# A change to a kernel

A Trainium2 kernel in raw Bass. Each change is traced through the code before it is run; then its result is given, and at the end why.

## The inputs

The reference program's inputs, by name, type and shape:

~~~text
x: float32 [16, 128, 128]
ctx_1024: float32 [16, 128, 128]
L0_attn_gamma1: float32 [128]
L0_attn_beta1: float32 [128]
L0_attn_wq: float32 [128, 16, 8]
L0_attn_wk: float32 [128, 16, 8]
L0_attn_wv: float32 [128, 16, 8]
L0_attn_wo: float32 [16, 8, 128]
L0_attn_w1: float32 [128, 512]
L0_attn_b1: float32 [512]
L0_attn_w2: float32 [512, 128]
L0_attn_b2: float32 [128]
L0_xattn_q_w: float32 [128, 128]
L0_xattn_q_b: float32 [128]
L0_xattn_kv_w: float32 [256, 128]
L0_xattn_kv_b: float32 [256]
L0_xattn_qn_w: float32 [8]
L0_xattn_qn_b: float32 [8]
L0_xattn_kn_w: float32 [8]
L0_xattn_kn_b: float32 [8]
L0_xattn_out_w: float32 [128, 128]
L0_xattn_out_b: float32 [128]
L0_ffn_W1: float32 [8, 128, 512]
L0_ffn_b1: float32 [8, 512]
L0_ffn_W2: float32 [8, 512, 128]
L0_ffn_b2: float32 [8, 128]
~~~

## The kernel

This version passes the check below. Parts that the changes do not touch are left out, as marked.

~~~python
from contextlib import ExitStack
import numpy as np
import concourse.bass as bass
from concourse import mybir
F32 = mybir.dt.float32
BF16 = mybir.dt.bfloat16
I32 = mybir.dt.int32
U32 = mybir.dt.uint32
ALU = mybir.AluOpType
ACT = mybir.ActivationFunctionType
AX = mybir.AxisListType
P = 128
B = 16
H = 16
HD = 8
GB = 4
G = B // GB
W = GB * P
NTOK = B * P
NF = 4
NE = 8
SLOTS = B + NE - 1
BLOCK = 3
REGION = NTOK + BLOCK * P
BLOCKS = NTOK // (BLOCK * P) + NE
ROW = P + 4
STAB = 0.001
LN_EXP = "natural_log_exp_and_others"
NO_TOKEN = 65536.0
TERMS_K = (0, 0, 0, 1, 1, 2)
TERMS_Q = (0, 1, 2, 0, 1, 0)
KROWS = HD * len(TERMS_K)
LEAD = 12
RING = 4
TILE = 32
PAIR = 3 * (HD + 1)
HALF = 64
CONSTS = ("ident", "center", "mean8", "same_head", "rotate", "cos", "sin", "lower", "ones", "row0")
XS_SEMS = 5
SMALL = 224
def block_sem(n):
    return n * XS_SEMS // BLOCKS
# ... lines 43 to 69 left out
def decoder_layer(nc, x, ctx_in, attn_w, w1, w2, col_params, row_params, xw, eW1, eb1, eW2, eb2, consts, ones_row,
                  out):
    packed_scr = [nc.dram_tensor(f"{n}_packed_scratch", (2, HD, len(TERMS_K), HD, NTOK), BF16).ap() for n in "kq"]
    sorted_scr = nc.dram_tensor("sorted_scratch", (NE * REGION, ROW), F32).ap()
    out_rows = out.rearrange("b s e -> (b s) e")
    with ExitStack() as ctx:
        def sb(name, shape, dt=F32):
            return ctx.enter_context(nc.sbuf_tensor(name, shape, dt))
        def sem(name):
            return ctx.enter_context(nc.semaphore(name))
        X = sb("X", [P, NTOK])
        N = sb("N", [P, NTOK])
        LNT = sb("LNT", [P, NTOK])
        QP = sb("QP", [P, NTOK])
        KP = sb("KP", [P, NTOK])
        V = sb("V", [P, NTOK])
        ADD = sb("ADD", [P, NTOK])
        CTX = sb("CTX", [P, NTOK])
        KVS = sb("KVS", [P, B, P + H])
        PART = sb("PART", [P, 2, 3, W], BF16)
        QPK = sb("QPK", [P, H // 2, NTOK], BF16)
        KPK = sb("KPK", [P, H // 2, NTOK], BF16)
# ... lines 92 to 95 left out
        KN = ew1_f[:, 0:NTOK]
        KQ = ew1_f[:, NTOK:2 * NTOK]
        KS = ew2_f[:, 0:NTOK]
        VA = [sb("VA", [P, B // 2 * H // 2 * PAIR + TILE]), ew2_f[:, NTOK:NTOK + B // 2 * H // 2 * PAIR + TILE]]
        VAUG = [t[:, 0:B // 2 * H // 2 * PAIR].rearrange("p (b i d) -> p b i d", b=B // 2, i=H // 2) for t in VA]
        OT = V[:, 0:W].rearrange("p (r w) -> p r w", r=2)
        EXPS = CTX[:, :].rearrange("p (r w) -> p r w", r=4)
        qpk_f = QPK[:, :, :].rearrange("p i t -> p (i t)").bitcast(F32)
        kpk_f = KPK[:, :, :].rearrange("p i t -> p (i t)").bitcast(F32)
        CTXT = qpk_f[:, 4096:6144]
        HT = [qpk_f.rearrange("p (c w) -> p c w", c=NF)[:, :, NTOK // 8:NTOK // 8 + W],
              KVS[:, :, :].rearrange("p b e -> p (b e)")[:, 0:NF * W].rearrange("p (c w) -> p c w", c=NF)]
        X2 = KVS[:, :, 0:ROW]
        XS = kpk_f[:, 0:BLOCK * BLOCKS * ROW].rearrange("p (s r) -> p s r", r=ROW)
        XST = qpk_f[:, 0:BLOCK * BLOCKS * P]
        HE = kpk_f[:, BLOCK * BLOCKS * ROW:BLOCK * BLOCKS * ROW + 2 * NF * P].rearrange("p (c t) -> p c t", c=2 * NF)
        C = sb("C", [P, len(CONSTS) * P + SMALL])
        K = {n: C[:, i * P:(i + 1) * P] for i, n in enumerate(CONSTS)}
# ... lines 114 to 119 left out
        WA = sb("WA", [P, 4, P])
        WQ, WK, WV, WO = (WA[:, n, :] for n in range(4))
        W1 = sb("W1", [P, NF * P])
        W2 = sb("W2", [P, NF, P])
        XW = sb("XW", [P, 4, P])
        XWT = sb("XWT", [P, 4, P])
        cols = sb("cols", [P, 18])
        GAMMA, BETA, QB, KB, QNW, QNB, KNW, KNB = (cols[:, i:i + 1] for i in range(8))
        QBC, KBC = cols[:, 16:17], cols[:, 17:18]
# ... lines 129 to 137 left out
        RD = sb("RD", [P, B, H])
        M = sb("M", [P, RING, H])
        NEGM = sb("NEGM", [H, RING, P], BF16)
# ... lines 141 to 143 left out
        OH = sb("OH", [P, B, NE])
        CUM = sb("CUM", [P, B + 1, NE])
# ... lines 146 to 156 left out
        XBS = ADD[:, 0:P]
        RES = ADD[:, P:3 * P].rearrange("p (a e) -> p a e", a=2)
        OUTN = ADD[:, 3 * P:4 * P]
# ... lines 160 to 163 left out
        ps = ctx.enter_context(nc.psum_tensor("ps", [P, 8, W], F32))
        def cs(g):
            return slice(g * W, (g + 1) * W)
        def blk(t, b):
            return t[:, b * P:(b + 1) * P]
        def rows_of(t, g):
            return t[:, cs(g)].rearrange("p (b e) -> p b e", b=GB)
        def bank_rows(bank):
            return ps[:, bank, :].rearrange("p (b e) -> p b e", b=GB)
        def head_bank(t, g):
            return ((1, 1, 2, 3)[g] if t else (6 if g < G - 1 else 0))
        def var_bank(t, g):
            return (0, 0, 4, 5)[g] if t else (7 if g < G - 1 else 1)
        def x1_bank(g):
            return (0, 0, 4, 5)[g]
        def rot_bank(g):
            return (1, 6, 4, 6)[g]
        SQ = (KQ, QP); RS = (KS, KP); NORMED = (KN, V)
# ... lines 182 to 214 left out
        s_n8 = [sem("s_n8_k"), sem("s_n8_q")]
        s_aff = [sem("s_aff_k"), sem("s_aff_q")]
        s_hi = [sem("s_hi_k"), sem("s_hi_q")]
        s_r1 = [sem("s_r1_k"), sem("s_r1_q")]
        s_mid = [sem("s_mid_k"), sem("s_mid_q")]
        s_lo = [sem("s_lo_k"), sem("s_lo_q")]
        s_scr = [[sem(f"s_scr_{n}{i}") for i in range(2)] for n in "kq"]
        s_pack = [[sem(f"s_pack_k{g}") for g in range(G)], [sem(f"s_pack_q{g}") for g in range(G)]]
        s_qc = sem("s_qc"); s_rot = sem("s_rot"); s_t1 = sem("s_t1"); s_t2 = sem("s_t2"); s_qh = sem("s_qh")
        s_sm = sem("s_sm"); s_max = sem("s_max")
        s_mT = sem("s_mT"); s_negm = sem("s_negm")
        s_mrow = [sem(f"s_mrow{n}") for n in range(RING)]
        s_sc = sem("s_sc"); s_exp = sem("s_exp"); s_pv = sem("s_pv")
        s_otc = sem("s_otc"); s_otT = sem("s_otT")
        s_rd2 = sem("s_rd2"); s_on = sem("s_on")
        s_oT = sem("s_oT"); s_oTs = sem("s_oTs"); s_pr = sem("s_pr"); s_y2 = sem("s_y2"); s_x2 = sem("s_x2")
        s_x2id = sem("s_x2id")
        s_rt = sem("s_rt"); s_rt_pool = sem("s_rt_pool")
        s_oh = sem("s_oh"); s_rank = sem("s_rank")
        s_ranked = sem("s_ranked"); s_pos = sem("s_pos"); s_free = sem("s_free"); s_cnt = sem("s_cnt")
        s_fillm = sem("s_fillm"); s_sort = sem("s_sort"); s_pad = sem("s_pad"); s_rows = sem("s_rows"); s_xs = [sem(f"s_xs{n}") for n in range(XS_SEMS)]
        s_xsT = sem("s_xsT"); s_xst = sem("s_xst")
        s_eb2 = sem("s_eb2")
        s_h = sem("s_h"); s_ha = sem("s_ha"); s_hb = sem("s_hb"); s_ye = sem("s_ye")
        s_xb = sem("s_xb"); s_res = sem("s_res"); s_est = sem("s_est"); s_emv = sem("s_emv")
        s_elv = sem("s_elv"); s_ers = sem("s_ers"); s_outn = sem("s_outn")
        s_next = sem("s_next"); s_out = sem("s_out")
        def registers(values, engine, low, high):
            return nc.values_load_multi_w_load_instructions(
                values, engines=[engine], min_val=low, max_val=high)[1]
        def first_slots(engine):
            return registers(cnti[0:1, 1, :], engine, 0, SLOTS)
        def places(engine):
            return registers(shifti[0:1, :], engine, 0, BLOCK * BLOCKS - SLOTS)
        block = ctx.enter_context(nc.Block())
        @block.sync
        def _(sp):
# ... lines 252 to 266 left out
            def write_parts(t, g):
                for n in range(3):
                    sp.wait_ge((s_hi, s_mid, s_lo)[n][t], g + 1)
                    for m in [m for m, part in enumerate((TERMS_K, TERMS_Q)[t]) if part == n]:
                        sp.dma_start(packed_scr[t][:, :, m, :, cs(g)].rearrange("r d i s -> (r d) i s"), PART[:, g % 2, n, :]).then_inc(s_scr[t][g % 2], 16)
            def read_packed(t, g):
                sp.wait_ge(s_scr[t][g % 2], 16 * len(TERMS_K) * (g // 2 + 1))
                if t == 1 and g == 1:
                    sp.wait_ge(s_f2, 3)
                for r in range(2):
                    sp.dma_start((KPK, QPK)[t][HALF * r:HALF * r + KROWS, :, cs(g)],
                                 packed_scr[t][r].rearrange("d m i s -> (d m) i s")[:, :, cs(g)]).then_inc(s_pack[t][g], 16)
# ... lines 279 to 305 left out
            sp.wait_ge(s_pad, 16 * NE)
            sp.wait_ge(s_sc, 4 * B)
            for n in range(BLOCKS):
                sp.dma_start(XS[:, BLOCK * n:BLOCK * (n + 1), :],
                             sorted_scr[bass.ds(row[n], BLOCK * P), :].rearrange("(s p) r -> p s r", p=P)).then_inc(s_xs[block_sem(n)], 16)
        @block.tensor
        def _(pe):
            mm = nc.tensor.matmul
            def transposes(bank, src, g, done, k=GB):
                for j in range(k):
                    last = nc.tensor.transpose(ps[:, bank, j * P:(j + 1) * P], blk(src, g * GB + j), K["ident"])
                last.then_inc(done, 1)
            def keep_clock(n):
                for _ in range(n):
                    mm(ps[:, 7, 0:P], K["ident"], K["ident"], start=True, stop=True)
            pe.wait_ge(ld_mats, 16)
            def rows_to_features(n, g):
                pe.wait_ge(s_norm[n], g + 1)
                if g >= 2:
                    pe.wait_ge(s_lnT[n], g - 1)
                transposes(g % 2, N, g, s_nT[n])
            def qkv(g):
# ... lines 328 to 336 left out
                for i in range(2):
                    for j in range(GB):
                        last = mm(ps[:, 4 + 2 * (g % 2) + i, j * P:(j + 1) * P],
                                  blk(LNT, g * GB + j), (WK, WV)[i], start=True, stop=True)
                    last.then_inc(s_kv, 1)
            for g in range(G + 1):
# ... lines 343 to 359 left out
            def keys(g):
                pe.wait_ge(s_cTs, g + 1)
                if 1 <= g < G - 1:
                    pe.wait_ge(s_n8[0], g)
                    pe.wait_ge(s_lv[0], g)
                mm(ps[:, head_bank(0, g), :], XWT[:, 1, :], CTXT[:, cs(g)], start=True, stop=True).then_inc(s_kc, 1)
                for j in range(GB):
                    last = mm(ps[:, var_bank(0, g), j * P:(j + 1) * P], blk(CTXT, g * GB + j), XWT[:, 2, :],
                              start=True, stop=True)
                last.then_inc(s_v2, 1)
            def variances(t, g):
                pe.wait_ge(s_sq[t], g + 1)
                if t == 0:
                    pe.wait_ge(s_vaug, g + 1)
                mm(ps[:, var_bank(t, g), :], K["mean8"], SQ[t][:, cs(g)], start=True, stop=True).then_inc(s_var[t], 1)
            pe.wait_ge(ld_const, 16)
            for g in range(G):
# ... lines 377 to 383 left out
                for j in range(GB):
                    b = g * GB + j
                    mm(ps[:, g % 2, j * P:(j + 1) * P], blk(KP, b), blk(V, b), start=True, stop=True)
                    last = mm(ps[:, 2 + g % 2, j:j + 1], blk(KP, b), K["ones"][:, 0:1], start=True, stop=True)
                last.then_inc(s_kvs, 1)
                if g == 0:
# ... lines 390 to 428 left out
            def ffn1(g):
                pe.wait_ge(s_lnT[1], g + 1)
                for c in range(NF):
                    if g >= 1:
                        pe.wait_ge(s_g1, NF * (g - 1) + c + 1)
                    elif c == 2:
                        pe.wait_ge(s_n8[0], G - 1)
                        pe.wait_ge(s_lv[0], G - 1)
                    mm(ps[:, 4 + c, :], W1[:, c * P:(c + 1) * P], LNT[:, cs(g)], start=True, stop=True).then_inc(s_f1, 1)
                    if g == 0 and c == 0:
                        variances(0, G - 1)
            def x1_T(g):
                pe.wait_ge(s_norm[2], g + 1)
                if g >= 2:
                    pe.wait_ge(s_g1, NF * G)
                transposes(x1_bank(g), N, g, s_nT[2])
            def queries(g):
                pe.wait_ge(s_lnT[2], g + 1)
                if g >= 2:
                    pe.wait_ge(s_g2, g + 1)
                mm(ps[:, head_bank(1, g), :], XWT[:, 0, :], LNT[:, cs(g)], start=True, stop=True).then_inc(s_qc, 1)
            def rotate(g):
                pe.wait_ge(s_aff[1], g + 1)
                if g == 1:
                    pe.wait_ge(s_g1, NF * G)
                if g == 2:
                    pe.wait_ge(s_lv[1], 3)
                if g == 3:
                    pe.wait_ge(s_t2, 2)
                mm(ps[:, rot_bank(g), :], K["rotate"], V[:, cs(g)], start=True, stop=True).then_inc(s_rot, 1)
            def ffn2(g):
# ... lines 460 to 464 left out
                for j in range(GB):
# ... lines 466 to 468 left out
                    last = mm(o, K["row0"], rows[:, 0, :], start=False, stop=True)
                    if j == 1 and g == 1:
                        queries(0)
                    if j == 1 and g == 2:
                        pe.wait_ge(s_t2, 1)
                        queries(1)
                    if j == 2 and g == 3:
                        rotate(1)
                last.then_inc(s_f2, 1)
# ... lines 478 to 497 left out
            def unit(u):
                b, r = divmod(u, 4)
                return b, r % 2, r // 2
            def max_unit(u):
                b, r = divmod(u, 4)
                return b, 1 - r % 2, r // 2
            def wait_for_max(u):
                b = u // 4
                if u % (4 * GB) == 0:
                    pe.wait_ge(s_pack[0][b // GB], 32)
                    pe.wait_ge(s_pack[1][b // GB], 32)
                if u == 0:
                    pe.wait_ge(s_lv[1], 2)
                if u == 1:
                    pe.wait_ge(s_sq[1], 2)
                if u >= 2:
                    pe.wait_ge(s_max, u - 1)
            def score_for_max(u, j):
                b, par, half = max_unit(u)
                t = slice(b * P, (b + 1) * P)
                last = mm(ps[:, u % 2, j * P:(j + 1) * P], QPK[HALF * par:HALF * par + KROWS, 4 * half + j, t],
                          KPK[HALF * par:HALF * par + KROWS, 4 * half + j, t], start=True, stop=True)
                if j == 3:
                    last.then_inc(s_sm, 1)
            def scores_for_max(u):
                wait_for_max(u)
                wait_for_max(u + 1)
                for j in range(4):
                    score_for_max(u, j)
                    score_for_max(u + 1, j)
            def max_T(b):
                pe.wait_ge(s_max, 4 * (b + 1))
                if b >= 1:
                    pe.wait_ge(s_negm, b)
                nc.tensor.transpose(ps[0:H, 7, 0:P], M[:, b % RING, :], K["ident"]).then_inc(s_mT, 1)
            def scores(u, m):
# ... lines 534 to 546 left out
                for j in range(4):
                    last = mm(ps[:, 2 + u % 2, j * P:(j + 1) * P], KPK[HALF * par:HALF * par + KROWS + 1, 4 * half + j, t],
                              QPK[HALF * par:HALF * par + KROWS + 1, 4 * half + j, t], start=True, stop=True)
                    if j == 3:
                        last.then_inc(s_sc, 1)
                    if m < 4 * B:
                        score_for_max(m, j)
            def times_v(u):
                b, par, half = unit(u)
                pe.wait_ge(s_exp, u + 1)
                if u % 4 == 0 and b >= 2:
                    pe.wait_ge(s_otc, b - 1)
                if u == 0:
                    pe.wait_ge(s_lv[1], G)
                if u == 4:
                    pe.wait_ge(s_t2, G)
                if u == 0:
                    pe.wait_ge(s_vaug, G)
                for j in range(4):
                    c = (b % 8 * 8 + 4 * half + j) * PAIR + par * (HD + 1)
                    last = mm(ps[TILE * j:TILE * (j + 1), 5 + b % 2, half * P:(half + 1) * P], VA[b // 8][:, c:c + TILE],
                              EXPS[:, u % 4, j * P:(j + 1) * P], start=(par == 0), stop=(par == 1))
                last.then_inc(s_pv, 1)
            def results_T(b):
                pe.wait_ge(s_otc, b + 1)
                if b == 0:
                    pe.wait_ge(s_t2, 3)
                if b >= 1:
                    pe.wait_ge(s_on, b)
                if b >= GB and b % GB == 0:
                    pe.wait_ge(s_oTs, b // GB)
                if b > GB and b % GB == 1:
                    pe.wait_ge(s_y, G + b // GB)
                for j in range(2):
                    last = nc.tensor.transpose(ps[:, 4, j * P:(j + 1) * P], OT[:, b % 2, j * P:(j + 1) * P], K["ident"])
                last.then_inc(s_otT, 1)
            def rows_T(g):
                pe.wait_ge(s_on, GB * (g + 1))
                transposes(4, KP, g, s_oT)
            def ranks(g):
                pe.wait_ge(s_oh, g + 1)
                b = slice(g * GB, (g + 1) * GB)
                o = ps[:, 7, 0:GB * NE]
                mm(o, K["lower"], OH[:, b, :].rearrange("p b e -> p (b e)"), start=True, stop=False)
                last = mm(o, K["ones"], CUM[:, b, :].rearrange("p b e -> p (b e)"), start=False, stop=True)
                if g == G - 1:
                    last = mm(ps[:, 7, GB * NE:(GB + 1) * NE], K["ones"], CUM[:, B, :], start=True, stop=True)
                last.then_inc(s_rank, 1)
            def project(g):
                pe.wait_ge(s_oTs, g + 1)
                pe.wait_ge(s_on, min(GB * (g + 1) + 1, B))
                for j in range(GB):
                    last = mm(ps[:, 4, j * P:(j + 1) * P], blk(QP, g * GB + j), XWT[:, 3, :], start=True, stop=True)
                last.then_inc(s_pr, 1)
            pe.wait_ge(s_g1, NF * G)
            x1_T(2)
# ... lines 603 to 617 left out
            scores_for_max(8)
            pe.wait_ge(s_negm, 1)
            keep_clock(3)
            max_T(1)
            scores_for_max(10)
            pe.wait_ge(s_negm, 2)
            keep_clock(4)
            rotate(2)
            for u in range(4 * B):
                b, r = divmod(u, 4)
                scores(u, u + LEAD)
                if u >= 2:
                    times_v(u - 2)
                if u == 1:
                    rotate(3)
                if r == 0 and b >= 2:
                    results_T(b - 2)
                if r == 1 and b + 2 < B:
                    if b > 2 * GB and b % GB == 2:
                        pe.wait_ge(s_ranked, b // GB - 1)
                    max_T(b + 2)
                if r == 2 and b > GB and b % GB == 1:
                    rows_T(b // GB - 1)
                if r == 2 and b > GB and b % GB == 2:
                    project(b // GB - 1)
                if r == 3 and b > 2 * GB and b % GB == 1:
                    pe.wait_ge(s_negm, min(b + 3, B))
                    ranks(b // GB - 2)
            times_v(4 * B - 2)
            times_v(4 * B - 1)
            results_T(B - 2)
            results_T(B - 1)
            rows_T(G - 1)
            project(G - 1)
            pe.wait_ge(s_negm, B)
            ranks(G - 2)
            pe.wait_ge(s_ranked, G - 1)
            ranks(G - 1)
            pe.wait_ge(s_cnt, 1)
            reg = first_slots(mybir.EngineType.PE)
            shift = places(mybir.EngineType.PE)
            pe.wait_ge(s_max, 4 * B)
            pe.wait_ge(s_sort, 16 * B)
            keep_clock(10)
            for n in range(BLOCKS):
                if n == 0 or block_sem(n) != block_sem(n - 1):
                    pe.wait_ge(s_xs[block_sem(n)], 16 * sum(block_sem(m) == block_sem(n) for m in range(BLOCKS)))
                if n >= 2:
                    pe.wait_ge(s_xst, n - 1)
                for j in range(BLOCK):
# ... lines 668 to 673 left out
            for h in range(NE):
                with pe.Fori(reg[h], reg[h + 1]) as t:
# ... lines 676 to 682 left out
                    for c in range(2 * NF):
                        e = (h + c // NF) % NE
                        if c % 2 == 0:
                            pe.wait_ge(s_ha if c < NF else s_hb, t * 2 + c % NF // 2 + 1)
                        last = mm(ps[:, 4, 0:P], HE[:, c, :], EW2[:, e, c % NF, :], start=(c == 0), stop=(c == 2 * NF - 1))
                    last.then_inc(s_ye, 1)
        @block.scalar
        def _(act):
            A = nc.scalar.activation
            def inv_std(n, g, eps):
                act.wait_ge(s_mv[n], g + 1)
                b = slice(g * GB, (g + 1) * GB)
                A(lnv[:, n, b], mv[:, n, b, 1], ACT.Ln, bias=eps).then_inc(s_lnv[n], 1)
                act.wait_ge(s_lnv[n], g + 1)
                A(rstd[:, n, b], lnv[:, n, b], ACT.Exp, scale=-0.5).then_inc(s_rstd[n], 1)
# ... lines 698 to 700 left out
            def affine_T(n, g):
                act.wait_ge(s_nT[n], g + 1)
                A(LNT[:, cs(g)], ps[:, g % 2, :], ACT.Identity, bias=BETA, scale=GAMMA).then_inc(s_lnT[n], 1)
            def square(t, g, done_mm, bias):
                act.wait_ge(done_mm, g + 1)
                if t == 1:
                    A(V[:, cs(g)], ps[:, head_bank(t, g), :], ACT.Identity, bias=bias)
                A(SQ[t][:, cs(g)], ps[:, head_bank(t, g), :], ACT.Square, bias=bias).then_inc(s_sq[t], 1)
            def head_inv_std(t, g):
                act.wait_ge(s_var[t], g + 1)
                A(RS[t][:, cs(g)], ps[:, var_bank(t, g), :], ACT.Ln, bias=1e-6).then_inc(s_lv[t], 1)
                act.wait_ge(s_lv[t], g + 1)
                A(RS[t][:, cs(g)], RS[t][:, cs(g)], ACT.Exp, scale=-0.5).then_inc(s_rs[t], 1)
            def high_part(t, g):
                act.wait_ge((s_aff[0], s_qh)[t], g + 1)
                if g >= 2:
                    act.wait_ge(s_scr[t][g % 2], 16 * len(TERMS_K) * (g // 2))
                if t == 1 and g < 2:
                    act.wait_ge(s_scr[0][g % 2], 16 * len(TERMS_K) * (G // 2))
                nc.scalar.copy(PART[:, g % 2, 0, :], (KN, ADD)[t][:, cs(g)]).then_inc(s_hi[t], 1)
            def middle_part(t, g):
                act.wait_ge(s_r1[t], g + 1)
                nc.scalar.copy(PART[:, g % 2, 1, :], (KQ, KP)[t][:, cs(g)]).then_inc(s_mid[t], 1)
            def parts(t, g):
                high_part(t, g)
                middle_part(t, g)
            def copy_x1T(g):
                act.wait_ge(s_nT[2], g + 1)
                nc.scalar.copy(LNT[:, cs(g)], ps[:, x1_bank(g), :]).then_inc(s_lnT[2], 1)
            act.wait_ge(ld_small, 16)
            def copy_v(g):
                act.wait_ge(s_kv, 2 * g + 2)
                nc.scalar.copy(V[:, cs(g)], ps[:, 5 + 2 * (g % 2), :]).then_inc(s_v, 1)
# ... lines 734 to 765 left out
            for g in range(G + 1):
# ... lines 767 to 773 left out
                if g < G:
                    for c in range(NF):
                        act.wait_ge(s_f1, NF * g + c + 1)
                        if g >= 2 and c == 0:
                            act.wait_ge(s_f2, g - 1)
                        A(HT[g % 2][:, c, :], ps[:, 4 + c, :], ACT.Gelu, bias=B1C[:, c:c + 1]).then_inc(s_g1, 1)
# ... lines 780 to 797 left out
            def negate_max(b):
                act.wait_ge(s_mT, b + 1)
                if b >= RING:
                    act.wait_ge(s_mrow[b % RING], 16 * (b // RING))
                A(NEGM[:, b % RING, :], ps[0:H, 7, 0:P], ACT.Copy, scale=-1.0).then_inc(s_negm, 1)
                act.wait_ge(s_negm, b + 1)
                act.dma_start(QPK[KROWS:HALF + KROWS + 1:HALF, :, b * P:(b + 1) * P],
                              NEGM[:, b % RING, :]).then_inc(s_mrow[b % RING], 16)
# ... lines 806 to 816 left out
            def copy_oT(g):
                act.wait_ge(s_oT, g + 1)
                nc.scalar.copy(QP[:, cs(g)], ps[:, 4, :]).then_inc(s_oTs, 1)
            def copy_results(b):
                act.wait_ge(s_pv, 4 * (b + 1))
                if b == 0:
                    act.wait_ge(s_qh, 2)
                if b >= 2:
                    act.wait_ge(s_otT, b - 1)
                nc.scalar.copy(OT[:, b % 2, :], ps[:, 5 + b % 2, 0:2 * P]).then_inc(s_otc, 1)
            def inv_std_x2(g):
                act.wait_ge(s_y2, g + 1)
                b = slice(g * GB, (g + 1) * GB)
                A(lnv[:, 3, b], mv[:, 3, b, 1], ACT.Ln, bias=1e-5).then_inc(s_elv, 1)
                act.wait_ge(s_elv, g + 1)
                A(rstd[:, 3, b], lnv[:, 3, b], ACT.Exp, scale=-0.5).then_inc(s_ers, 1)
            for u in range(4 * B):
                b, r = divmod(u, 4)
                act.wait_ge(s_sc, u + 1)
                if u >= 4:
                    act.wait_ge(s_pv, u - 3)
# ... lines 838 to 846 left out
                if r == 1 and b + 2 < B:
                    negate_max(b + 2)
                if r == 2 and b >= 1:
                    copy_results(b - 1)
                if r == 3 and b > GB and b % GB == 1:
                    copy_oT(b // GB - 1)
                if r == 2 and b > GB and b % GB == 3:
                    inv_std_x2(b // GB - 1)
            copy_results(B - 1)
# ... lines 856 to 864 left out
            def slot_inv_std(t):
                act.wait_ge(s_emv, t + 1)
                A(emv[:, 2:3], emv[:, 1:2], ACT.Ln, bias=1e-5).then_inc(s_elv, 1)
                act.wait_ge(s_elv, t + G + 1)
                A(emv[:, 3:4], emv[:, 2:3], ACT.Exp, scale=-0.5).then_inc(s_ers, 1)
            for h in range(NE):
                with act.Fori(reg[h], reg[h + 1]) as t:
# ... lines 872 to 880 left out
        def _(dve):
            ts, tt, stt = nc.vector.tensor_scalar, nc.vector.tensor_tensor, nc.vector.scalar_tensor_tensor
            n_st = [0]
            def mean_var(src, n, g, done):
                for j in range(GB):
                    b = g * GB + j
                    nc.vector.bn_stats(st[:, b, :], src(b)).then_inc(s_st, 1)
                    n_st[0] += 1
                for j in range(GB):
                    b = g * GB + j
                    dve.wait_ge(s_st, n_st[0] - GB + 1 + j)
                    last = nc.vector.bn_aggr(mv[:, n, b, :], st[:, b, :])
                last.then_inc(done, 1)
            def normalise(dst, src, n, g, ready, done):
                dve.wait_ge(ready, g + 1)
                for j in range(GB):
                    b = g * GB + j
                    last = ts(dst(b), src(b), mv[:, n, b, 0:1], rstd[:, n, b:b + 1], ALU.subtract, ALU.mult)
                last.then_inc(done, 1)
            for g in range(G + 1):
                if g < G:
                    dve.wait_ge(ld_x[g], 16)
                    mean_var(lambda b: blk(X, b), 0, g, s_mv[0])
                if g >= 1:
                    normalise(lambda b: blk(N, b), lambda b: blk(X, b), 0, g - 1, s_rstd[0], s_norm[0])
            for g in range(G):
                dve.wait_ge(s_q, g + 1)
# ... lines 908 to 910 left out
            def head_norm(t, g, bias):
                dve.wait_ge(s_rs[t], g + 1)
                if t == 0:
                    stt(out=KN[:, cs(g)], in0=ps[:, head_bank(t, g), :], scalar=bias, in1=KS[:, cs(g)],
                        op0=ALU.add, op1=ALU.mult).then_inc(s_n8[t], 1)
                else:
                    tt(V[:, cs(g)], V[:, cs(g)], KP[:, cs(g)], ALU.mult).then_inc(s_n8[t], 1)
            def values(g):
                dve.wait_ge(s_v2, g + 1)
                for j in range(GB):
                    b = g * GB + j
                    for a in range(2):
                        c = 2 * a * (HD + 1)
                        last = tt(VAUG[b // 8][:, b % 8, :, c:c + HD],
                                  ps[:, var_bank(0, g), j * P:(j + 1) * P].rearrange("p (i a d) -> p i a d", a=2, d=HD)[:, :, a, :],
                                  rows[:, 1, :].rearrange("p (i a d) -> p i a d", a=2, d=HD)[:, :, a, :], ALU.add)
                last.then_inc(s_vaug, 1)
# ... lines 928 to 940 left out
            for g in range(G):
# ... lines 942 to 948 left out
                for j in range(GB):
                    b = g * GB + j
                    dve.wait_ge(s_rd1, 2 * g + j // 2 + 1)
                    o = ps[:, 4 + j // 2, (j % 2) * 2 * P:(j % 2) * 2 * P + P]
                    last = tt(blk(KP, b).rearrange("p (h d) -> p h d", d=HD), o.rearrange("p (h d) -> p h d", d=HD),
                              RD[:, b, :][:, :, None].to_broadcast([P, H, HD]), ALU.mult)
                last.then_inc(s_att, 1)
            head_norm(0, 1, KBC)
            for g in range(G):
# ... lines 958 to 961 left out
                dve.wait_ge(s_add, g + 1)
                mean_var(lambda b: blk(ADD, b), 1, g, s_mv[1])
            for g in range(G):
                normalise(lambda b: blk(N, b), lambda b: blk(ADD, b), 1, g, s_rstd[1], s_norm[1])
            head_norm(0, 2, KBC)
            values(3)
            head_norm(0, 3, KBC)
            def first_sum(g):
                dve.wait_ge(s_g2, g + 1)
                dve.wait_ge(s_2x, g + 1)
                tt(LNT[:, cs(g)], LNT[:, cs(g)], X[:, cs(g)], ALU.add).then_inc(s_y, 1)
                dve.wait_ge(s_y, g + 1)
                mean_var(lambda b: blk(LNT, b), 2, g, s_mv[2])
            def normalise_x1(g):
                normalise(lambda b: blk(N, b), lambda b: blk(LNT, b), 2, g, s_rstd[2], s_norm[2])
            def times_sin(g):
                dve.wait_ge(s_rot, g + 1)
                tt(QP[:, cs(g)].rearrange("p (b s) -> p b s", b=GB), bank_rows(rot_bank(g)),
                   K["sin"][:, None, :].to_broadcast([P, GB, P]), ALU.mult).then_inc(s_t2, 1)
            def add_rotation(g):
                if g < G - 1:
                    times_sin(g)
                dve.wait_ge(s_t1, g + 1)
                dve.wait_ge(s_t2, g + 1)
                tt(ADD[:, cs(g)], ADD[:, cs(g)], QP[:, cs(g)], ALU.add).then_inc(s_qh, 1)
# ... lines 987 to 997 left out
            def maxima(u):
                b, r = divmod(u, 4)
                par, half = 1 - r % 2, r // 2
                dve.wait_ge(s_sm, u + 1)
                if r == 0 and b >= RING:
                    dve.wait_ge(s_mT, b - RING + 1)
                c = par * 8 + half * 4
                nc.vector.tensor_reduce(M[:, b % RING, c:c + 4], bank_rows(u % 2), AX.X, ALU.max).then_inc(s_max, 1)
            def attention_rows(b):
                dve.wait_ge(s_otT, b + 1)
                o = ps[:, 4, 0:2 * P].rearrange("p (i x) -> p i x", x=TILE)[:, :, 0:2 * (HD + 1)].rearrange("p (f j) (a d) -> p f j a d", f=2, a=2)
                nc.vector.reciprocal(RD[:, b, :].rearrange("p (f j a) -> p f j a", f=2, j=4), o[:, :, :, :, HD]).then_inc(s_rd2, 1)
                dve.wait_ge(s_rd2, b + 1)
                tt(blk(KP, b).rearrange("p (j f a d) -> p f j a d", j=4, f=2, a=2), o[:, :, :, :, 0:HD],
                   RD[:, b, :].rearrange("p (f j a) -> p f j a", f=2, j=4)[:, :, :, :, None].to_broadcast([P, 2, 4, 2, HD]), ALU.mult).then_inc(s_on, 1)
            def add_x1(g):
                dve.wait_ge(s_pr, g + 1)
                dve.wait_ge(s_x1b, g + 1)
                tt(N[:, cs(g)], ps[:, 4, :], X[:, cs(g)], ALU.add).then_inc(s_y, 1)
                dve.wait_ge(s_y, G + g + 1)
            def normalise_x2(g):
                normalise(lambda b: X2[:, b, 0:P], lambda b: blk(N, b), 3, g, s_ers, s_x2)
            steps = [0]
            def step(ins):
                steps[0] += 1
                ins.then_inc(s_rt, 1)
                dve.wait_ge(s_rt, steps[0])
            def whole_parts(g):
                bs = slice(g * GB, (g + 1) * GB)
                dve.wait_ge(s_x2, g + 1)
                SUM, MAG, NEAR, UP = (rt[:, i, bs] for i in range(4))
                step(tt(SUM, X2[:, bs, 0], X2[:, bs, 1], ALU.add))
                step(stt(out=MAG, in0=SUM, scalar=-1.0, in1=SUM, op0=ALU.mult, op1=ALU.max))
                step(nc.vector.tensor_copy(rti[:, 0, bs], MAG))
                step(nc.vector.tensor_copy(NEAR, rti[:, 0, bs]))
                step(tt(UP, NEAR, MAG, ALU.is_gt))
                step(tt(NEAR, NEAR, UP, ALU.subtract))
            def experts(g):
                bs = slice(g * GB, (g + 1) * GB)
                SUM, NEAR, NEG, HH = (rt[:, i, bs] for i in (0, 2, 4, 5))
                whole, mod = rti[:, 0, bs], rti[:, 1, bs]
                step(ts(NEG, SUM, 0.0, -2.0, ALU.is_lt, ALU.mult))
                step(stt(out=HH, in0=NEG, scalar=1.0, in1=NEAR, op0=ALU.add, op1=ALU.mult))
                step(ts(HH, HH, 32.0, None, ALU.add))
                step(nc.vector.tensor_copy(whole, HH))
                step(ts(mod, whole, NE - 1, None, ALU.bitwise_and))
                step(nc.vector.tensor_copy(HH, mod))
                step(tt(OH[:, bs, :], HH[:, :, None].to_broadcast([P, GB, NE]), expert_no[:, None, :].to_broadcast([P, GB, NE]),
                        ALU.is_equal))
            def count_experts(g):
                dve.wait_ge(s_oh, g)
                for b in range(g * GB, (g + 1) * GB - 1):
                    step(tt(CUM[:, b + 1, :], CUM[:, b, :], OH[:, b, :], ALU.add))
                b = (g + 1) * GB - 1
                tt(CUM[:, b + 1, :], CUM[:, b, :], OH[:, b, :], ALU.add).then_inc(s_oh, 1)
                dve.wait_ge(s_oh, g + 1)
            def place(g):
                bs = slice(g * GB, (g + 1) * GB)
                HH = rt[:, 6, bs]
                dve.wait_ge(s_rank, g + 1)
                if g >= 1:
                    dve.wait_ge(s_pos, g)
                tt(rank[:, :, :], ps[:, 7, 0:GB * NE].rearrange("p (b e) -> p b e", e=NE), OH[:, bs, :],
                   ALU.mult).then_inc(s_ranked, 1)
                dve.wait_ge(s_ranked, g + 1)
                step(nc.vector.tensor_reduce(HH, rank[:, :, :], AX.X, ALU.add))
                nc.vector.tensor_copy(posu[:, bs], HH).then_inc(s_pos, 1)
# ... lines 1065 to 1072 left out
            add_rotation(2)
            for u in range(4 * B):
                b, r = divmod(u, 4)
                if u + LEAD < 4 * B:
                    maxima(u + LEAD)
                if u == 2:
                    times_sin(3)
                if u == 3:
                    add_rotation(3)
                if r == 1 and b >= 2:
                    attention_rows(b - 2)
                if r == 3 and b > GB and b % GB == 2:
                    add_x1(b // GB - 1)
                if r == 0 and b > GB and b % GB == 3:
                    mean_var(lambda b: blk(N, b), 3, b // GB - 1, s_y2)
                if r == 0 and b > 2 * GB and b % GB == 2:
                    place(b // GB - 2)
            attention_rows(B - 2)
            attention_rows(B - 1)
            add_x1(G - 1)
            mean_var(lambda b: blk(N, b), 3, G - 1, s_y2)
            place(G - 2)
            normalise_x2(G - 1)
            whole_parts(G - 1)
            experts(G - 1)
            count_experts(G - 1)
            place(G - 1)
            free = ps[:, 7, GB * NE:(GB + 1) * NE]
            nc.vector.tensor_copy(cnti[:, 0, 0:NE], free).then_inc(s_free, 1)
            step(tt(more[:, :, :], free[:, :, None].to_broadcast([P, NE, B - 1]), thresholds, ALU.is_gt))
            nc.vector.tensor_reduce(cnt[:, 0, 0, :], more[:, :, :], AX.X, ALU.add)
            step(nc.vector.tensor_reduce(cnt[:, 0, 1, :], more[:, :, BLOCK - 1:B - 1:BLOCK], AX.X, ALU.add))
            nc.vector.memset(first[:, :, :], 0.0)
            step(ts(cnt[:, 0, :, :], cnt[:, 0, :, :], 1.0, None, ALU.add))
            step(ts(skip[:, :], cnt[:, 0, 1, 0:NE - 1], -float(BLOCK * P), float(REGION), ALU.mult, ALU.add))
# ... lines 1108 to 1129 left out
            def slot_norm(t):
                dve.wait_ge(s_ers, t + G + 1)
                dve.wait_ge(s_out, t * 16 + 16)
                dve.wait_ge(s_next, t + 1)
                nc.vector.tensor_copy(tok_u[:, :], tok_next[:, :])
                ts(OUTN[:, :], RES[:, 0, :], emv[:, 0:1], emv[:, 3:4], ALU.subtract, ALU.mult).then_inc(s_outn, 1)
# ... lines 1136 to 1154 left out
        def _(pool):
# ... lines 1156 to 1166 left out
            def low(t, g, src, rest):
                pool.wait_ge(s_hi[t], g + 1)
                tt(rest[:, cs(g)], src[:, cs(g)], PART[:, g % 2, 0, :], ALU.subtract).then_inc(s_r1[t], 1)
                pool.wait_ge(s_mid[t], g + 1)
                tt(PART[:, g % 2, 2, :], rest[:, cs(g)], PART[:, g % 2, 1, :], ALU.subtract).then_inc(s_lo[t], 1)
            def key_parts(g):
                pool.wait_ge(s_n8[0], g + 1)
                ts(KN[:, cs(g)], KN[:, cs(g)], KNW, KNB, ALU.mult, ALU.add).then_inc(s_aff[0], 1)
                low(0, g, KN, KQ)
# ... lines 1176 to 1182 left out
            def x1_plus_bias(g):
                pool.wait_ge(s_norm[2], g + 1)
                tt(rows_of(X, g), rows_of(N, g), rows[:, 2, :][:, None, :].to_broadcast([P, GB, P]), ALU.add).then_inc(s_x1b, 1)
            def query_affine(g):
                pool.wait_ge(s_n8[1], g + 1)
                ts(V[:, cs(g)], V[:, cs(g)], QNW, QNB, ALU.mult, ALU.add).then_inc(s_aff[1], 1)
                pool.wait_ge(s_aff[1], g + 1)
                tt(rows_of(ADD, g), rows_of(V, g), K["cos"][:, None, :].to_broadcast([P, GB, P]), ALU.mult).then_inc(s_t1, 1)
# ... lines 1191 to 1204 left out
            pool.wait_ge(s_f2, G)
            nc.gpsimd.tensor_copy(X2[:, :, P:ROW], token_no[:, :, None].to_broadcast([P, B, ROW - P])).then_inc(s_x2id, 1)
            pool.wait_ge(s_qc, G)
            pool.dma_start(EB2, eb2[None, :, :].to_broadcast([P, NE, P])).then_inc(s_out, 16)
# ... lines 1209 to 1214 left out
            def pool_step(ins):
                pool_steps[0] += 1
                ins.then_inc(s_rt_pool, 1)
                pool.wait_ge(s_rt_pool, pool_steps[0])
            def normalise_rows(g):
                pool.wait_ge(s_ers, g + 1)
                for j in range(GB):
                    b = g * GB + j
                    last = ts(X2[:, b, 0:P], blk(N, b), mv[:, 3, b, 0:1], rstd[:, 3, b:b + 1], ALU.subtract, ALU.mult)
                last.then_inc(s_x2, 1)
            def route(g):
                bs = slice(g * GB, (g + 1) * GB)
                SUM, MAG, NEAR, UP, SIGN, HH = (rt[:, i, bs] for i in range(6))
                whole = rti[:, 0, bs]
                pool.wait_ge(s_x2, g + 1)
                pool_step(tt(SUM, X2[:, bs, 0], X2[:, bs, 1], ALU.add))
                pool_step(ts(SIGN, SUM, 0.0, 2.0, ALU.is_ge, ALU.mult))
                pool_step(ts(SIGN, SIGN, -1.0, 1.0, ALU.add, ALU.mult))
                pool_step(tt(MAG, SUM, SIGN, ALU.mult))
                pool_step(nc.gpsimd.tensor_copy(whole, MAG))
                pool_step(nc.gpsimd.tensor_copy(NEAR, whole))
                pool_step(tt(UP, NEAR, MAG, ALU.subtract))
                pool_step(ts(UP, UP, 0.0, 1.0, ALU.is_gt, ALU.mult))
                pool_step(tt(NEAR, NEAR, UP, ALU.subtract))
                pool_step(tt(HH, NEAR, SIGN, ALU.mult))
                pool_step(ts(MAG, HH, 1.0 / NE, 4.0, ALU.mult, ALU.add))
                pool_step(nc.gpsimd.tensor_copy(whole, MAG))
                pool_step(nc.gpsimd.tensor_copy(NEAR, whole))
                pool_step(tt(MAG, MAG, NEAR, ALU.subtract))
                pool_step(ts(UP, MAG, 0.0, float(NE), ALU.is_lt, ALU.mult))
                pool_step(ts(MAG, MAG, float(NE), 1.0, ALU.mult, ALU.mult))
                pool_step(tt(HH, MAG, UP, ALU.add))
                pool_step(tt(OH[:, bs, :], HH[:, :, None].to_broadcast([P, GB, NE]), expert_no[:, None, :].to_broadcast([P, GB, NE]),
                             ALU.subtract))
                pool_step(ts(OH[:, bs, :], OH[:, bs, :], 0.0, 1.0, ALU.is_equal, ALU.mult))
                if g == 0:
                    pool_step(nc.gpsimd.tensor_copy(CUM[:, 0, :], region))
                for b in range(g * GB, (g + 1) * GB - 1):
                    pool_step(tt(CUM[:, b + 1, :], CUM[:, b, :], OH[:, b, :], ALU.add))
                b = (g + 1) * GB - 1
                tt(CUM[:, b + 1, :], CUM[:, b, :], OH[:, b, :], ALU.add).then_inc(s_oh, 1)
                pool.wait_ge(s_oh, g + 1)
            def scatter(g):
                pool.wait_ge(s_pos, g + 1)
                pool.wait_ge(s_x2, g + 1)
                for b in range(g * GB, (g + 1) * GB):
                    if g < 2:
                        pool.wait_ge(s_sc, 16 * g + 41 + 2 * (b % GB))
                    pool.indirect_dma_start(sorted_scr, bass.IndirectOffsetOnAxis(ap=posu[:, b:b + 1], axis=0),
                                            X2[:, b, :], None).then_inc(s_sort, 16)
            normalise_rows(0)
            route(0)
            scatter(0)
            normalise_rows(1)
            route(1)
            scatter(1)
            normalise_rows(2)
            route(2)
            scatter(2)
            scatter(3)
            pool.wait_ge(s_cnt, 1)
            pool.wait_ge(s_eb2, 2)
            last_row = pool.to_reg(NTOK - 1)
            reg = first_slots(mybir.EngineType.Pool)
            shift = places(mybir.EngineType.Pool)
            nc.gpsimd.memset(tok_next[:, :], int(NO_TOKEN)).then_inc(s_next, 1)
            pool.wait_ge(s_xsT, BLOCKS)
            def slot_out(n):
                pool.wait_ge(s_cnt, 1)
                pool.wait_ge(s_outn, n)
                pool.indirect_dma_start(out_rows, bass.IndirectOffsetOnAxis(ap=tok_u[:, 0:1], axis=0),
                                        OUTN[:, :], None, bounds_check=last_row, oob_is_err=False).then_inc(s_out, 16)
            for h in range(NE):
# ... lines 1288 to 1295 left out
def kernel(**inputs):
# ... lines 1297 to 1303 left out
    def give(name, v):
        arrays[name] = v = _np.ascontiguousarray(v)
        args.append(nc.dram_tensor(name, v.shape, _mybir.dt.from_np(v.dtype), kind="ExternalInput").ap())
    def per_unit(v):
        return _np.moveaxis(v.reshape(v.shape[:-1] + (NF, P)), -1, 0)
    def per_head(v):
        return _np.tile(_np.repeat(v, 8), 2)
# ... lines 1311 to 1322 left out
    kv_w = a["L0_xattn_kv_w"]
    place = _np.arange(H)
    head = 8 * (place % 4 // 2) + 2 * (place // 4) + place % 2
    out_w = a["L0_xattn_out_w"].reshape(P, H, HD)[:, head].reshape(P, P)
    give("in_xw_dram", _np.stack([a["L0_xattn_q_w"], kv_w[:P], kv_w[P:], out_w]))
# ... lines 1328 to 1333 left out
    args.append(nc.dram_tensor("out_0_dram", (B, P, P), F32, kind="ExternalOutput").ap())
# ... lines 1335 to 1338 left out
~~~

## The check

Each version is built for the chip and then run in the instruction-level simulator with its race detector on. The run must end, and the outputs must be finite and agree with the reference within bounds. A version can fail by a data race, a semaphore race, a deadlock, NaN or inf, wrong values, a read of memory that it has not written, or a refusal by the build. The simulator fills memory that was never written with NaN and refuses most reads of bytes that still belong to an earlier tile. The race detector takes semaphore waits and drains, with what follows from them, as order. Queue order serves between TensorE's matmuls and transposes, except in the row-tile case below; on another engine it does not order a compute instruction's write after an earlier compute instruction's read, whatever the distance. It also counts as data races, when nothing orders them, two engines on one PSUM bank and 32-partition quadrant, reads included; two matmuls from different row tiles of one tiling mode into one bank and quadrant; and two Pool instructions in which different Q7 cores both read or both write the same 16 partitions, the cores being counted from each operand's start partition. A wait on an engine's compute instruction covers its earlier compute instructions. Most reads of SBUF or PSUM bytes last written under another tensor's name are refused, padding included.

## Change 1, to the kernel above

~~~diff
--- before.py
+++ after.py
@@ -227,7 +227,7 @@
         s_sc = sem("s_sc"); s_exp = sem("s_exp"); s_pv = sem("s_pv")
         s_otc = sem("s_otc"); s_otT = sem("s_otT")
         s_rd2 = sem("s_rd2"); s_on = sem("s_on")
-        s_oT = sem("s_oT"); s_oTs = sem("s_oTs"); s_pr = sem("s_pr"); s_y2 = sem("s_y2"); s_x2 = sem("s_x2")
+        s_oT = sem("s_oT"); s_oTs = sem("s_oTs"); s_pr = sem("s_pr"); s_y2 = sem("s_y2"); s_x2 = sem("s_x2"); s_x2v = sem("s_x2v")
         s_x2id = sem("s_x2id")
         s_rt = sem("s_rt"); s_rt_pool = sem("s_rt_pool")
         s_oh = sem("s_oh"); s_rank = sem("s_rank")
@@ -633,23 +633,26 @@
                 if r == 0 and b >= 2:
                     results_T(b - 2)
                 if r == 1 and b + 2 < B:
-                    if b > 2 * GB and b % GB == 2:
-                        pe.wait_ge(s_ranked, b // GB - 1)
+                    if b == 2 * GB + 3:
+                        pe.wait_ge(s_ranked, 1)
                     max_T(b + 2)
                 if r == 2 and b > GB and b % GB == 1:
                     rows_T(b // GB - 1)
                 if r == 2 and b > GB and b % GB == 2:
                     project(b // GB - 1)
-                if r == 3 and b > 2 * GB and b % GB == 1:
-                    pe.wait_ge(s_negm, min(b + 3, B))
-                    ranks(b // GB - 2)
+                if u == 4 * (2 * GB + 2) + 2:
+                    pe.wait_ge(s_negm, b + 3)
+                    ranks(0)
+                if u == 4 * (3 * GB + 3) + 2:
+                    pe.wait_ge(s_negm, B)
+                    ranks(1)
             times_v(4 * B - 2)
             times_v(4 * B - 1)
             results_T(B - 2)
             results_T(B - 1)
             rows_T(G - 1)
             project(G - 1)
-            pe.wait_ge(s_negm, B)
+            pe.wait_ge(s_ranked, G - 2)
             ranks(G - 2)
             pe.wait_ge(s_ranked, G - 1)
             ranks(G - 1)
@@ -1016,7 +1019,7 @@
                 tt(N[:, cs(g)], ps[:, 4, :], X[:, cs(g)], ALU.add).then_inc(s_y, 1)
                 dve.wait_ge(s_y, G + g + 1)
             def normalise_x2(g):
-                normalise(lambda b: X2[:, b, 0:P], lambda b: blk(N, b), 3, g, s_ers, s_x2)
+                normalise(lambda b: X2[:, b, 0:P], lambda b: blk(N, b), 3, g, s_ers, s_x2v)
             steps = [0]
             def step(ins):
                 steps[0] += 1
@@ -1024,7 +1027,7 @@
                 dve.wait_ge(s_rt, steps[0])
             def whole_parts(g):
                 bs = slice(g * GB, (g + 1) * GB)
-                dve.wait_ge(s_x2, g + 1)
+                dve.wait_ge(s_x2v, g - 1)
                 SUM, MAG, NEAR, UP = (rt[:, i, bs] for i in range(4))
                 step(tt(SUM, X2[:, bs, 0], X2[:, bs, 1], ALU.add))
                 step(stt(out=MAG, in0=SUM, scalar=-1.0, in1=SUM, op0=ALU.mult, op1=ALU.max))
@@ -1085,10 +1088,16 @@
                     add_x1(b // GB - 1)
                 if r == 0 and b > GB and b % GB == 3:
                     mean_var(lambda b: blk(N, b), 3, b // GB - 1, s_y2)
-                if r == 0 and b > 2 * GB and b % GB == 2:
-                    place(b // GB - 2)
+                if u == 4 * (3 * GB + 3) + 3:
+                    normalise_x2(2)
+                if u == 4 * (2 * GB + 3):
+                    place(0)
+            place(1)
+            whole_parts(2)
             attention_rows(B - 2)
             attention_rows(B - 1)
+            experts(2)
+            count_experts(2)
             add_x1(G - 1)
             mean_var(lambda b: blk(N, b), 3, G - 1, s_y2)
             place(G - 2)
@@ -1256,10 +1265,10 @@
                 pool.wait_ge(s_oh, g + 1)
             def scatter(g):
                 pool.wait_ge(s_pos, g + 1)
-                pool.wait_ge(s_x2, g + 1)
+                pool.wait_ge(s_x2 if g < 2 else s_x2v, g % 2 + 1)
                 for b in range(g * GB, (g + 1) * GB):
-                    if g < 2:
-                        pool.wait_ge(s_sc, 16 * g + 41 + 2 * (b % GB))
+                    if g == 0:
+                        pool.wait_ge(s_sc, 46 + 2 * b)
                     pool.indirect_dma_start(sorted_scr, bass.IndirectOffsetOnAxis(ap=posu[:, b:b + 1], axis=0),
                                             X2[:, b, :], None).then_inc(s_sort, 16)
             normalise_rows(0)
@@ -1268,8 +1277,6 @@
             normalise_rows(1)
             route(1)
             scatter(1)
-            normalise_rows(2)
-            route(2)
             scatter(2)
             scatter(3)
             pool.wait_ge(s_cnt, 1)
~~~

### Trace

1. The hunks, in order.
   - A new semaphore `s_x2v`.
   - PE loop: the `s_ranked` wait before `max_T` now sits only at b = 11. `ranks(0)` moves from u=39 to u=42 and `ranks(1)` from u=55 to u=62. All of these use bank 7. After the loop, `wait_ge(s_negm, B)` becomes `wait_ge(s_ranked, 2)`.
   - DVE: `normalise_x2` increments `s_x2v`, and `whole_parts` waits for `s_x2v >= g-1`.
   - DVE loop: `normalise_x2(2)` at u=63 and `place(0)` at u=44 (was 40). `place(1)`, `whole_parts(2)`, `experts(2)` and `count_experts(2)` come after the loop.
   - Pool: `scatter` waits on `s_x2` or `s_x2v`, and its `s_sc` thresholds become 46, 48, 50, 52 for group 0 only. `normalise_rows(2)` and `route(2)` are removed.

2. Can counts on `s_x2` and `s_x2v` mix? `s_x2` now gets Pool increments only: 1 and 2 from `normalise_rows(0)` and `(1)`. `s_x2v` gets DVE increments only: 1 from `normalise_x2(2)` and 2 from `normalise_x2(3)`. `whole_parts(2)` waits for 1 and `whole_parts(3)` for 2. `scatter` uses `g % 2 + 1`, so it waits for 1, 2, 1, 2 on the right semaphore. Pool's `route` waits for `s_x2 >= 1` and `>= 2`. The split keeps two engines off one count.

3. Bank 7 around `ranks(0)`. At u=41, PE issues `max_T(12)`. ACT's `negate_max(12)` at u=41 reads bank 7 and raises `s_negm` to 13. At u=42 PE waits `s_negm >= b + 3 = 13`, so the ACT read is closed before `ranks(0)` writes. The next `max_T` is `max_T(13)` at u=45 (b=11), exactly where `b == 2 * GB + 3` makes PE wait `s_ranked >= 1`. `place(0)` raises that count with the same `tt` that reads bank 7. No `max_T` falls at u=43 or 44, so the ranks are intact.

4. Could the wait at u=45 deadlock? DVE at u=44 runs `maxima(56)`, which needs `s_sm` 57; PE gives that inside `scores(44, 56)`. DVE then runs `mean_var` for group 1, whose N came from `add_x1(1)` at DVE u=43, fed by `project(1)` at PE u=42, issued before `ranks(0)`. Then `place(0)` needs `s_rank` 1. `ranks(0)` needs `s_oh` 1 from `route(0)`, which needs `s_ers` 1 from ACT u=30. Nothing in that chain needs PE beyond u=44.

5. `ranks(1)` at u=62. The last `max_T` is `max_T(15)` at u=53, and `wait_ge(s_negm, B)` closes ACT's last read. The earlier DVE read by `place(0)` was closed at u=45. `s_oh` 2 comes from `route(1)`. Before it Pool runs `scatter(0)`, needing `s_pos` 1 (DVE u=44) and at most `s_sc` 52 (PE u=51), then `normalise_rows(1)`, needing `s_ers` 2 (ACT u=46). All precede PE u=62, so no cycle forms.

6. `normalise_x2(2)` at DVE u=63 waits `s_ers >= 3`. ACT's `inv_std_x2(2)` runs at u=62 (b=15, r=2) and needs `s_y2` 3. `mean_var` for group 2 gives that at DVE u=60, from `add_x1(2)` at u=59. Before it ACT runs `copy_results(14)`: `s_pv` 60 comes from `times_v(59)` at PE u=61, and `s_otT` 13 from `results_T(12)` at u=56. These are met.

7. Does that write race on KVS? Blocks 8 to 11 of X2 start at element 144·8 = 1152, inside HT[1]'s first 2048 elements, which `ffn2(3)` reads. DVE has passed `s_sm` waits on PE matmuls issued after `ffn2(3)`, which covers those reads and the Gelu writes before them. Pool's token copy writes columns 128 to 131, while DVE writes 0 to 127. The two are disjoint.

8. After the loop on DVE: `place(1)` waits `s_rank` 2 and its own `s_pos` 1. `rank` is rewritten after `place(0)`'s reduce, which `step` waited for. `whole_parts(2)` and `experts(2)` touch `rt`, `rti` and OH only in blocks 8 to 11, which Pool no longer writes. Each stage goes through `step`, whose counter follows program order. The operations are those already used for group 3.

9. CUM hand-over: `count_experts(2)` waits `s_oh >= 2`, so CUM[:,8,:] from `route(1)` is final. It writes 9 to 12 and raises `s_oh` to 3. `count_experts(3)` waits for 3 and raises it to 4. Can different increments meet one `s_oh` wait? DVE's third increment is ordered after Pool's second by that wait, so no.

10. Tail order. PE runs `results_T(14)`, `results_T(15)`, `rows_T(3)`, `project(3)`, waits `s_ranked` 2, then runs `ranks(2)` with `s_oh` 3. DVE runs `place(1)`, `whole_parts(2)`, `attention_rows(14)` and `(15)`, `experts(2)`, `count_experts(2)`, `add_x1(3)`, `mean_var`, `place(2)`. `results_T(15)` needs `s_on` 15 from `attention_rows(14)`; `project(3)` needs `s_on` 16. Both are given before DVE blocks on `s_pr` 4. `ranks(2)` then finds both counts given. `place(1)` needs `ranks(1)`, which precedes the tail on PE. The dropped `s_negm` wait was already taken at u=62.

11. Bank 7 in the tail: `ranks(2)` overwrites what `place(1)` reads, and `s_ranked` 2 closes that. `ranks(3)` waits `s_ranked` 3 from `place(2)`. Both start with `start=True`, which the Trainium skill's PSUM page describes as clearing the written bits, so old bits do not add.

12. Scatters. `scatter(1)` lost its `s_sc` wait, but `s_pos` 2 follows `ranks(1)`, which sits behind `scores(62)` on PE: effectively `s_sc` 63, no earlier than before. `scatter(2)` waits `s_pos` 3 and `s_x2v` 1; `scatter(3)` waits `s_pos` 4 and `s_x2v` 2. `s_sort` still totals 16·B. Positions depend on ranks, not on timing.

13. Left-out lines (sp 279-305, act 856-864 among them) cannot be checked for a wait on `s_x2` above 2. Printed users of `s_x2` are all consistent.

14. Weighing: no fault appears in the printed lines. The riskiest access is `ranks(0)` writing bank 7 between `max_T(12)` and `max_T(13)`. It is closed by `wait_ge(s_negm, b + 3)` on one side and `wait_ge(s_ranked, 1)` at b = 11 on the other. The forecast is that the version passes, with the residual risk in unseen waits.

Verdict before the run: it passes the check (chance of passing: 88 in 100).

### Result

The version passed the check. It also gave the right result on a Trainium2 chip.

## Why change 1 passed

A near version failed with a semaphore race:

~~~text
SemaphoreRace: DVE (I-4272) increments semaphore 218:s_x2 from 2 to 3 and is not ordered after Pool (I-5048)'s wait for it >= 2, which can be met by Pool (I-5046) (incremented it to 2) and also by this update: on hardware the wait may pass after either.
~~~

From that version to this one:

~~~diff
--- before.py
+++ after.py
@@ -228,5 +228,5 @@
         s_otc = sem("s_otc"); s_otT = sem("s_otT")
         s_rd2 = sem("s_rd2"); s_on = sem("s_on")
-        s_oT = sem("s_oT"); s_oTs = sem("s_oTs"); s_pr = sem("s_pr"); s_y2 = sem("s_y2"); s_x2 = sem("s_x2")
+        s_oT = sem("s_oT"); s_oTs = sem("s_oTs"); s_pr = sem("s_pr"); s_y2 = sem("s_y2"); s_x2 = sem("s_x2"); s_x2v = sem("s_x2v")
         s_x2id = sem("s_x2id")
         s_rt = sem("s_rt"); s_rt_pool = sem("s_rt_pool")
@@ -1020,5 +1020,5 @@
                 dve.wait_ge(s_y, G + g + 1)
             def normalise_x2(g):
-                normalise(lambda b: X2[:, b, 0:P], lambda b: blk(N, b), 3, g, s_ers, s_x2)
+                normalise(lambda b: X2[:, b, 0:P], lambda b: blk(N, b), 3, g, s_ers, s_x2v)
             steps = [0]
             def step(ins):
@@ -1028,5 +1028,5 @@
             def whole_parts(g):
                 bs = slice(g * GB, (g + 1) * GB)
-                dve.wait_ge(s_x2, g + 1)
+                dve.wait_ge(s_x2v, g - 1)
                 SUM, MAG, NEAR, UP = (rt[:, i, bs] for i in range(4))
                 step(tt(SUM, X2[:, bs, 0], X2[:, bs, 1], ALU.add))
@@ -1266,5 +1266,5 @@
             def scatter(g):
                 pool.wait_ge(s_pos, g + 1)
-                pool.wait_ge(s_x2, g + 1)
+                pool.wait_ge(s_x2 if g < 2 else s_x2v, g % 2 + 1)
                 for b in range(g * GB, (g + 1) * GB):
                     if g == 0:
~~~

The easiest place to break is the hand-over of row normalisation from Pool to DVE. Pool raises `s_x2` twice, in `normalise_rows(0)` and `normalise_rows(1)`, and `route(1)` and `scatter(1)` wait for 2.

In the near version DVE's `normalise_x2(2)` raised the same semaphore. It waits for `s_ers` 3, which comes by way of ACT, PE and DVE. `place(0)` orders it after Pool's first increment only. The first order on Pool's second increment, through `ranks(1)`, reaches DVE at `place(1)`, after the loop. So DVE's increment could be the second one and meet a wait for 2 before Pool's rows were finished. The message says this of DVE (I-4272) against Pool (I-5048) and Pool (I-5046). I-5048 is likely the wait in `route(1)`.

Here `normalise_x2` passes `s_x2v`. `whole_parts` waits `s_x2v, g - 1` and `scatter` waits `s_x2 if g < 2 else s_x2v`, so each count has one incrementing engine.

The kernel before the change shared `s_x2` safely. DVE's only increment, to 4, came after `place(G - 2)`, which needs `ranks(2)`, hence `route(2)`, hence Pool's wait for 3. The rule, that different increments must not be able to meet one wait, comes from the message.

The trace in hindsight. Step 2 decided it: "The split keeps two engines off one count", with the waits 1, 2, 1, 2 recounted correctly. It did not work out that a shared count would have left DVE's increment unordered with Pool's second. Step 9 applied the same test to `s_oh`, where DVE waits for 2 before raising it to 3, so that shared count is safe.

The bank 7 order in steps 3, 5 and 11 and the scatter count of 63 in step 12 recount correctly.

Step 7 leaned on the partly left-out `ffn2`. Step 13 left open unseen waits on `s_x2` above 2; the completed run settles that none blocks.

To carry over. When work on some groups moves to another engine that raises the same semaphore, check that each new increment is ordered after the other engine's increment that an earlier wait needs; otherwise give the new engine its own semaphore and rebase every wait.
